# A change to a kernel

A Trainium2 kernel in Tile for eight cores. Each change is traced through the code before it is run; then its result is given, and at the end why.

## The inputs

From the reference program:

~~~python
kernel_name = 'mk_seq_preln_d1_jaxref_r4_a8d051'
~~~

The reference program's inputs, by name, type and shape, before any split over the cores:

~~~text
L0_attn_x: bfloat16 [4, 2048, 256]
L0_attn_ln_g: bfloat16 [256]
L0_attn_ln_b: bfloat16 [256]
L0_attn_h1_w1: bfloat16 [256, 1024]
L0_attn_h1_b1: bfloat16 [1024]
L0_attn_h1_w2: bfloat16 [1024, 256]
L0_attn_h1_b2: bfloat16 [256]
L0_attn_h2_w1: bfloat16 [256, 1024]
L0_attn_h2_b1: bfloat16 [1024]
L0_attn_h2_w2: bfloat16 [1024, 256]
L0_attn_h2_b2: bfloat16 [256]
L0_attn_fm_w1: bfloat16 [256, 1024]
L0_attn_fm_b1: bfloat16 [1024]
L0_attn_fm_w2: bfloat16 [1024, 256]
L0_attn_fm_b2: bfloat16 [256]
L0_ffn_routing_W: bfloat16 [8, 256]
L0_ffn_expert_bias: bfloat16 [8]
L0_ffn_sW1: bfloat16 [256, 128]
L0_ffn_sb1: bfloat16 [128]
L0_ffn_sW2: bfloat16 [128, 256]
L0_ffn_sb2: bfloat16 [256]
L0_ffn_rW1: bfloat16 [8, 256, 128]
L0_ffn_rb1: bfloat16 [8, 128]
L0_ffn_rW2: bfloat16 [8, 128, 256]
L0_ffn_rb2: bfloat16 [8, 256]
~~~

## The kernel

This version passes the check below.

~~~python
import numpy as np
import concourse.tile as tile
from concourse import bass, mybir
from concourse.libnrt import PhysicalAddress, get_dma_mask_from_physical, logical_to_physical_core_id
F32 = mybir.dt.float32
BF16 = mybir.dt.bfloat16
ACTF = mybir.ActivationFunctionType
ALU = mybir.AluOpType
ENG = mybir.EngineType
GROUPS = [list(range(8))]
EPS = 1e-5
NODE = 128
PHYS = [[logical_to_physical_core_id(lg, par, trn_type="TRN2") for lg in range(NODE)] for par in range(2)]
LOGICAL = [{ph: lg for lg, ph in enumerate(m)} for m in PHYS]
def input_shard_spec():
    return {"L0_attn_x": (("core_a", "core_b"), "hbm", None)}
def point_to_point(tc, cc, sem, dst_of, src, target_of, ranks_of):
    for arm in tc.SwitchCoreId([ENG.Pool], n=4 * NODE):
        par = arm.node_id_4 & 1
        lg = LOGICAL[par][arm.pa.phys]
        rank = lg % 8
        phys = lambda r: PHYS[par][lg - rank + r]
        t = target_of(rank)
        if t is not None:
            pa = PhysicalAddress.from_phys(phys(t))
            cc.remote_dma(dst_of(rank), src, remote_sem=sem, pid=pa.pnc, routing_id=arm.pa.rid,
                          dma_engine_mask=get_dma_mask_from_physical(phys(rank), phys(t)))
        else:
            cc.wait_entry_barrier(synchronizes=[src])
        senders = ranks_of(rank)
        if senders:
            inc = sum(bin(get_dma_mask_from_physical(phys(s), phys(rank))).count("1") for s in senders)
            cc.wait_inc(sem, inc, acquire=[dst_of(s) for s in senders])
def kernel(tc, ins, outs):
    nc = tc.nc
    x_d = ins["L0_attn_x"].rearrange("a t d -> (a t) d")
    out_d = outs[0].rearrange("b s d -> (b s) d")
    D, DI, T, NT, C, NC = 256, 1024, 1024, 8, 512, 2
    TPC = C // 128
    g = lambda k: ins["L0_" + k][:]
    with (
        tc.sbuf_pool(name="const", bufs=1) as cp,
        tc.sbuf_pool(name="work", bufs=2) as wp,
        tc.psum_pool(name="psum", bufs=1) as pp,
        tc.manual_schedule(engines={ENG.PE, ENG.Activation}),
    ):
        x_sb = cp.tile([128, NT, D], BF16, name="x_sb")
        def load_x(lo, hi, eng=None):
            (eng or nc.sync).dma_start(out=x_sb[:, lo:hi, :],
                                       in_=x_d[128 * lo : 128 * hi, :].rearrange("(j p) d -> p j d", p=128))
        load_x(0, 2)
        load_x(2, 4)
        load_x(4, 8)
        rows_a = cp.tile([12, 128], BF16, name="rows_a")
        def load_row(eng, r, k, n):
            eng.dma_start(out=rows_a[r : r + n, :], in_=g(k).rearrange("(n p) -> n p", p=128))
        nc.scalar.preload_act_table_set("gelu_and_others")
        load_row(nc.scalar, 0, "attn_ln_g", 2)
        load_row(nc.scalar, 2, "attn_ln_b", 2)
        load_row(nc.gpsimd, 4, "attn_h2_b1", 8)
        def follow(inst, behind):
            tc.add_manual_dep(inst.ins, behind.ins.name, mybir.DependencyInfo(mybir.DependencyClass.NoSync, mybir.DependencyReason.DATA))
            return inst
        w1, w2 = {}, {}
        def load_w1(nm):
            w1[nm] = cp.tile([128, 2, DI], BF16, name=f"w1_{nm}")
            nc.sync.dma_start(out=w1[nm][:], in_=g(f"attn_{nm}_w1").rearrange("(k p) n -> p k n", p=128))
        def load_w2(nm):
            w2[nm] = cp.tile([128, 8, D], BF16, name=f"w2_{nm}")
            nc.sync.dma_start(out=w2[nm][:], in_=g(f"attn_{nm}_w2").rearrange("(k p) n -> p k n", p=128))
        warm = cp.tile([128, C], BF16, name="warm")
        nc.vector.memset(warm[:], 0.0)
        ident = cp.tile([128, 128], BF16, name="ident")
        nc.gpsimd.memset(ident[:], 1.0)
        nc.gpsimd.affine_select(out=ident[:], in_=ident[:], pattern=[[-1, 128]], compare_op=ALU.is_equal,
                                fill=0.0, base=0, channel_multiplier=1)
        mhalf = cp.tile([128, 8], F32, name="mhalf")
        nc.gpsimd.memset(mhalf[:], -0.5)
        def ps_misc(shape, dt, name):
            return pp.tile(shape, dt, name=name, tag="misc", bufs=2)
        def ps_l1(name):
            return pp.tile([128, C], F32, name=name, tag="l1", bufs=4)
        def ps_acc(name):
            return pp.tile([128, 2, D], F32, name=name, tag="acc", bufs=2)
        wps = ps_misc([128, C], F32, "wps")
        ca_ps = ps_misc([128, 12], BF16, "ca_ps")
        for i in range(10):
            nc.tensor.matmul(wps[:], lhsT=warm[:, 0:128], rhs=warm[:], start=True, stop=True)
            if i == 7:
                nc.tensor.transpose(ca_ps[:], rows_a[:], ident[0:12, 0:12])
        ca = cp.tile([128, 12], F32, name="ca")
        load_w1("h2")
        def bcast(nm, vec):
            t = cp.tile([128, D], BF16, name=nm)
            nc.sync.dma_start(out=t[:], in_=vec.unsqueeze(0).to_broadcast([128, D]))
            return t
        load_w2("h2")
        g_bc = bcast("g_bc", g("attn_ln_g"))
        b_bc = bcast("b_bc", g("attn_ln_b"))
        h2b2_bc = bcast("h2b2_bc", g("attn_h2_b2"))
        NB = 28
        rows = cp.tile([NB, 128], BF16, name="rows")
        ofs = {}
        r = 0
        for k, n in (("attn_h1_b1", 8), ("attn_h1_b2", 2), ("attn_fm_b1", 8), ("ffn_sb1", 1), ("ffn_rb1", 8)):
            v = g(k)
            if len(v.shape) == 1:
                v = v.rearrange("(n p) -> n p", p=128)
            nc.sync.dma_start(out=rows[r : r + n, :], in_=v)
            ofs[k] = r
            r += n
        NB_USED = r
        rw_rows = cp.tile([8, D], BF16, name="rw_rows")
        nc.sync.dma_start(out=rw_rows[:], in_=g("ffn_routing_W"))
        load_w1("h1")
        load_w2("h1")
        fmb2_bc = bcast("fmb2_bc", g("attn_fm_b2"))
        pid = nc.sync.partition_id()
        load_w1("fm")
        load_w2("fm")
        ew1 = cp.tile([128, 2, 9, 128], BF16, name="ew1")
        for k in range(2):
            nc.sync.dma_start(out=ew1[:, k, 0:8, :], in_=g("ffn_rW1")[:, 128 * k : 128 * k + 128, :].rearrange("e p h -> p e h"))
        nc.sync.dma_start(out=ew1[:, :, 8, :], in_=g("ffn_sW1").rearrange("(k p) h -> p k h", p=128))
        ew2 = cp.tile([128, 9, D], BF16, name="ew2")
        nc.sync.dma_start(out=ew2[:, 0:8, :], in_=g("ffn_rW2").rearrange("e p d -> p e d"))
        nc.sync.dma_start(out=ew2[:, 8, :], in_=g("ffn_sW2"))
        eb2 = cp.tile([128, D], BF16, name="eb2")
        dmask = cp.tile([128, 128], BF16, name="dmask")
        ebias = cp.tile([128, 8], BF16, name="ebias")
        nc.sync.dma_start(out=ebias[:], in_=g("ffn_expert_bias").unsqueeze(0).to_broadcast([128, 8]))
        cf_pad = [cp.tile([128, TPC, 128], BF16, name=f"cf_pad{c}") for c in range(NC)]
        S_in = cp.tile([128, 2 * D], BF16, name="S_in")
        PIECES = [(0, 2), (2, 2), (4, 1), (5, 1), (6, 1), (7, 1)]
        every = [cp.tile([128, 7, n * D], BF16, name=f"every{j}") for j, n in PIECES]
        def clear_buffers(behind):
            follow(nc.vector.memset(S_in[:], 0.0), behind)
            for t in cf_pad:
                follow(nc.vector.memset(t[:], 0.0), behind)
                nc.vector.memset(t[:, :, 8:9], 1.0)
        def late_constants(behind):
            follow(nc.gpsimd.memset(dmask[:], 1.0), behind)
            nc.gpsimd.affine_select(out=dmask[:], in_=dmask[:], pattern=[[1, 128]], compare_op=ALU.is_ge,
                                    fill=0.0, base=0, channel_multiplier=-1)
            follow(nc.gpsimd.memset(eb2[:], 0.0), behind)
            nc.sync.dma_start(out=eb2[0:8, :], in_=g("ffn_rb2"))
            nc.sync.dma_start(out=eb2[8:9, :], in_=g("ffn_sb2").unsqueeze(0))
        def mean_var(src, name):
            n = len(src)
            mv = wp.tile([128, n, 2], F32, name="mv_" + name)
            for j, s in enumerate(src):
                st = wp.tile([128, 6], F32, name="st_" + name, bufs=4)
                nc.vector.bn_stats(out=st[:], in_=s)
                nc.vector.bn_aggr(out=mv[:, j, :], in_=st[:])
            return mv
        def stats(src, name):
            n = len(src)
            mv = mean_var(src, name)
            rs = wp.tile([128, n], F32, name="rs_" + name)
            nc.vector.tensor_scalar(out=rs[:], in0=mv[:, :, 1], scalar1=EPS, scalar2=None, op0=ALU.add)
            nc.gpsimd.tensor_tensor(out=rs[:], in0=rs[:], in1=mhalf[:, 0:n], op=ALU.pow)
            return mv, rs
        def norm(out, src, mean, rstd, eng=None):
            (eng or nc.vector).tensor_scalar(out=out, in0=src, scalar1=mean, scalar2=rstd, op0=ALU.subtract, op1=ALU.mult)
        evacs = []
        def transpose_cols(dst, src_tiles, lo, affine=False, on_act=()):
            w = 128 * len(src_tiles)
            for k in range(2):
                tp = ps_misc([128, C], BF16, "tp")
                for j, s in enumerate(src_tiles):
                    nc.tensor.transpose(tp[:, 128 * j : 128 * j + 128], s[:, 128 * k : 128 * k + 128], ident[:])
                o = dst[:, k, lo : lo + w]
                if k in on_act:
                    if affine:
                        nc.scalar.activation(out=o, in_=tp[:, 0:w], func=ACTF.Identity, scale=ca[:, k : k + 1], bias=ca[:, 2 + k : 3 + k])
                    else:
                        nc.scalar.copy(out=o, in_=tp[:, 0:w])
                elif affine:
                    evacs.append(nc.vector.tensor_scalar(out=o, in0=tp[:, 0:w], scalar1=ca[:, k : k + 1], scalar2=ca[:, 2 + k : 3 + k],
                                                         op0=ALU.mult, op1=ALU.add))
                else:
                    nc.vector.tensor_copy(out=o, in_=tp[:, 0:w])
        def keep_warm(n):
            ps = ps_l1("l1_w")
            for _ in range(n):
                nc.tensor.matmul(ps[:], lhsT=warm[:, 0:128], rhs=warm[:], start=True, stop=True)
        cols = cp.tile([128, NB], F32, name="cols")
        def col(k, i):
            if k == "attn_h2_b1":
                return ca[:, 4 + i : 5 + i]
            return cols[:, ofs[k] + i : ofs[k] + i + 1]
        def mlp_l1(nm, rhsT, c, h=None, lo=0, hi=C, hooks={}):
            if h is None:
                h = wp.tile([128, 9, C], BF16, name="h", bufs=3)
            for m in range(8):
                ps = ps_l1("l1")
                for k in range(2):
                    nc.tensor.matmul(ps[:, lo:hi], lhsT=w1[nm][:, k, 128 * m : 128 * m + 128], rhs=rhsT[:, k, c * C + lo : c * C + hi],
                                     start=(k == 0), stop=(k == 1))
                nc.scalar.activation(out=h[:, m, lo:hi], in_=ps[:, lo:hi], func=ACTF.Gelu, bias=col(f"attn_{nm}_b1", m))
                if m in hooks:
                    hooks[m]()
            return h
        def l2_pair(h, wt, jj, evac, ks=range(8), pre=None, between=None):
            ps = ps_acc("acc")
            for q in range(2):
                i = 2 * jj + q
                first = True
                if pre is not None:
                    pre(ps[:, q, :], i)
                    first = False
                for k in ks:
                    nc.tensor.matmul(ps[:, q, :], lhsT=h[:, k, 128 * i : 128 * i + 128], rhs=wt[:, k, :], start=first, stop=(k == ks[-1]))
                    first = False
                if q == 0 and between is not None:
                    between()
            evac(jj, ps)
        def l2_quad(h, wt, evac, ks=range(8), hooks={}):
            pss = [ps_acc("accq") for _ in range(2)]
            for k in ks:
                for i in range(TPC):
                    nc.tensor.matmul(pss[i // 2][:, i % 2, :], lhsT=h[:, k, 128 * i : 128 * i + 128], rhs=wt[:, k, :],
                                     start=(k == ks[0] and i % 2 == 0), stop=(k == ks[-1]), skip_group_check=True)
                if k in hooks:
                    hooks[k]()
            for jj in range(2):
                evac(jj, pss[jj])
        xh = cp.tile([128, NT, D], BF16, name="xh")
        n_tok = cp.tile([128, NT, D], BF16, name="n_tok")
        nT = cp.tile([128, 2, T], BF16, name="nT")
        xhb = cp.tile([128, NT, D], BF16, name="xhb")
        base = cp.tile([128, NT, D], BF16, name="base")
        mvx = cp.tile([128, NT, 2], F32, name="mvx")
        zs = {}
        rsx = {}
        def first_stats(lo, hi):
            n = hi - lo
            sts = []
            for j in range(lo, hi):
                sts.append(wp.tile([128, 6], F32, name="st_x", bufs=4))
                nc.vector.bn_stats(out=sts[-1][:], in_=x_sb[:, j, :])
            for j in range(lo, hi):
                nc.vector.bn_aggr(out=mvx[:, j, :], in_=sts[j - lo][:])
            rs = wp.tile([128, n], F32, name=f"rs_first{lo}", bufs=1)
            nc.vector.tensor_scalar(out=rs[:], in0=mvx[:, lo:hi, 1], scalar1=1.0 + EPS, scalar2=EPS * EPS, op0=ALU.mult, op1=ALU.add)
            rsx[lo] = rs
            return nc.gpsimd.tensor_tensor(out=rs[:], in0=rs[:], in1=mhalf[:, 0:n], op=ALU.pow)
        def first_norm(lo, hi):
            for i, j in enumerate(range(lo, hi)):
                z = wp.tile([128, D], BF16, name="z", bufs=8)
                norm(z[:], x_sb[:, j, :], mvx[:, j, 0:1], rsx[lo][:, i : i + 1])
                zs[j] = z
        def first_T(lo, hi):
            transpose_cols(nT, [zs[j] for j in range(lo, hi)], 128 * lo, True, on_act=(1,))
        def n_tokens(behind):
            for j in range(NT):
                follow(nc.gpsimd.tensor_tensor(out=n_tok[:, j, :], in0=zs[j][:], in1=g_bc[:], op=ALU.mult), behind)
                nc.gpsimd.tensor_tensor(out=n_tok[:, j, :], in0=n_tok[:, j, :], in1=b_bc[:], op=ALU.add)
        rs_xh = cp.tile([128, NT], F32, name="rs_xh")
        def xh_pow():
            nc.vector.tensor_scalar(out=rs_xh[:], in0=mvx[:, :, 1], scalar1=EPS, scalar2=None, op0=ALU.add)
            nc.gpsimd.tensor_tensor(out=rs_xh[:], in0=rs_xh[:], in1=mhalf[:, 0:NT], op=ALU.pow)
        def xh_norm():
            for j in range(NT):
                norm(xh[:, j, :], x_sb[:, j, :], mvx[:, j, 0:1], rs_xh[:, j : j + 1])
        def residuals():
            for j in range(NT):
                nc.gpsimd.tensor_tensor(out=xhb[:, j, :], in0=xh[:, j, :], in1=b_bc[:], op=ALU.add)
            for j in range(NT):
                nc.gpsimd.tensor_tensor(out=base[:, j, :], in0=x_sb[:, j, :], in1=xh[:, j, :], op=ALU.add)
                nc.gpsimd.tensor_tensor(out=base[:, j, :], in0=base[:, j, :], in1=fmb2_bc[:], op=ALU.add)
        W2t = cp.tile([128, NT, D], BF16, name="W2t", tag="W2t_out")
        W2T = cp.tile([128, 2, T], BF16, name="W2T")
        W1T = cp.tile([128, 2, T], BF16, name="W1T")
        w2_done = []
        def w2_evac(c):
            def f(jj, ps):
                j = TPC * c + 2 * jj
                w2_done.append(nc.vector.tensor_tensor(out=W2t[:, j : j + 2, :], in0=ps[:], in1=h2b2_bc[:].unsqueeze(1).to_broadcast([128, 2, D]), op=ALU.add))
            return f
        P = [cp.tile([128, 2, D], F32, name=f"P{i}") for i in range(3)]
        S_tot = cp.tile([128, 2 * D], BF16, name="S_tot")
        def state(u):
            ps = ps_acc("acc_s")
            for k in range(2):
                for i in range(2):
                    j = 2 * u + i
                    nc.tensor.matmul(ps[:, k, :], lhsT=W2t[:, j, 128 * k : 128 * k + 128], rhs=n_tok[:, j, :],
                                     start=(i == 0), stop=(i == 1))
            if u == 0:
                nc.vector.tensor_copy(out=P[0][:], in_=ps[:])
            elif u < 3:
                nc.vector.tensor_tensor(out=P[u][:], in0=ps[:], in1=P[u - 1][:], op=ALU.add)
            else:
                nc.vector.tensor_tensor(out=S_tot[:].rearrange("p (a b) -> p a b", a=2), in0=ps[:], in1=P[2][:], op=ALU.add)
        def w1_l2(h, c):
            pss = [ps_acc("acc_w1")[:].rearrange("p a b -> p (a b)") for _ in range(2)]
            def mm(m, k):
                nc.tensor.matmul(pss[m], lhsT=w2["h1"][:, k, 128 * m : 128 * m + 128], rhs=h[:, k, 0:C], start=(k == 0), stop=(k == 7))
            def evac(m):
                o = W1T[:, m, c * C : (c + 1) * C]
                nc.scalar.activation(out=o, in_=pss[m], func=ACTF.Identity, bias=col("attn_h1_b2", m))
            for m, ks in ((0, range(0, 6)), (1, range(0, 4)), (0, range(6, 8)), (1, range(4, 8))):
                for k in ks:
                    mm(m, k)
            evac(0)
            evac(1)
        gt = cp.tile([128, NT, D], BF16, name="gt")
        uT = cp.tile([128, 2, T], BF16, name="uT")
        Sp = [cp.tile([128, 2, D], BF16, name=f"Sp{i}") for i in range(4)]
        def attn_scores(c):
            W3 = {}
            pss = [ps_l1("l1_w3") for _ in range(2)]
            for k in range(2):
                for u in range(2):
                    for i in range(2):
                        j, w = TPC * c + 2 * u + i, 256 - 128 * i
                        nc.tensor.matmul(pss[u][:, 256 * i : 256 * i + w], lhsT=W2T[:, k, 128 * j : 128 * j + 128], rhs=W1T[:, k, 128 * j : 128 * j + w],
                                         start=(k == 0 and i == 0), stop=(k == 1), skip_group_check=True)
            for u in range(2):
                t = wp.tile([128, 3, 128], BF16, name="W3s", bufs=4)
                p3 = pss[u][:, 0:384].rearrange("p (a b) -> p a b", a=3)
                nc.vector.tensor_tensor(out=t[:, 0::2, :], in0=p3[:, 0::2, :], in1=dmask[:].unsqueeze(1).to_broadcast([128, 2, 128]), op=ALU.mult)
                nc.scalar.copy(out=t[:, 1, :], in_=p3[:, 1, :])
                W3[u] = t
            return W3
        def attn_out(c, W3):
            for jj in range(TPC // 2):
                ps = ps_acc("acc_t")
                j = TPC * c + 2 * jj
                for q in range(2):
                    for k in range(2):
                        nc.tensor.matmul(ps[:, q, :], lhsT=W1T[:, k, 128 * (j + q) : 128 * (j + q) + 128], rhs=Sp[2 * c + jj][:, k, :],
                                         start=(q == 0 and k == 0), stop=False, skip_group_check=True)
                for q in range(2):
                    for s in range(q + 1):
                        m = 2 if s == 1 else q
                        nc.tensor.matmul(ps[:, q, :], lhsT=W3[jj][:, m, :], rhs=n_tok[:, j + s, :], start=False, stop=(s == q), skip_group_check=True)
                nc.scalar.activation(out=gt[:, TPC * c + 2 * jj : TPC * c + 2 * jj + 2, :], in_=ps[:], func=ACTF.Gelu)
        us = {}
        def chain1(c, jj):
            j = TPC * c + 2 * jj
            mv, rs = stats([gt[:, j + i, :] for i in range(2)], "t")
            x1 = wp.tile([128, 2, D], BF16, name="x1", bufs=4)
            if c == 1 and jj == 1:
                tg = wp.tile([128, 2, D], BF16, name="tg", bufs=2)
                for i in range(2):
                    nc.vector.scalar_tensor_tensor(out=tg[:, i, :], in0=gt[:, j + i, :], scalar=mv[:, i, 0:1], in1=g_bc[:], op0=ALU.subtract, op1=ALU.mult)
                for i in range(2):
                    nc.vector.scalar_tensor_tensor(out=x1[:, i, :], in0=tg[:, i, :], scalar=rs[:, i : i + 1], in1=xhb[:, j + i, :], op0=ALU.mult, op1=ALU.add)
            else:
                for i in range(2):
                    norm(x1[:, i, :], gt[:, j + i, :], mv[:, i, 0:1], rs[:, i : i + 1])
                nc.vector.tensor_tensor(out=x1[:], in0=x1[:], in1=g_bc[:].unsqueeze(1).to_broadcast([128, 2, D]), op=ALU.mult)
                nc.vector.tensor_tensor(out=x1[:], in0=x1[:], in1=xhb[:, j : j + 2, :], op=ALU.add)
            mv, rs = stats([x1[:, i, :] for i in range(2)], "x1")
            for i in range(2):
                u = wp.tile([128, D], BF16, name="u", bufs=8)
                norm(u[:], x1[:, i, :], mv[:, i, 0:1], rs[:, i : i + 1])
                us[j + i] = u
        x2 = cp.tile([128, NT, D], BF16, name="x2")
        xnT = cp.tile([128, 2, T], BF16, name="xnT")
        xs = {}
        def x2_evac(c, behind=None):
            def f(jj, ps):
                j = TPC * c + 2 * jj
                t = nc.vector.tensor_tensor(out=x2[:, j : j + 2, :], in0=ps[:], in1=base[:, j : j + 2, :], op=ALU.add)
                if behind is not None:
                    follow(t, behind)
            return f
        def chain2(c, jj):
            j = TPC * c + 2 * jj
            mv, rs = stats([x2[:, j + i, :] for i in range(2)], "x2")
            for i in range(2):
                t = wp.tile([128, D], BF16, name="xn", bufs=8)
                norm(t[:], x2[:, j + i, :], mv[:, i, 0:1], rs[:, i : i + 1])
                xs[j + i] = t
        rwT = cp.tile([128, 2, 8], BF16, name="rwT")
        def router(c):
            lp = ps_misc([128, TPC, 8], F32, "lp")
            for i in range(TPC):
                j = TPC * c + i
                for k in range(2):
                    nc.tensor.matmul(lp[:, i, :], lhsT=xnT[:, k, 128 * j : 128 * j + 128], rhs=rwT[:, k, :], start=(k == 0), stop=(k == 1))
            lg = wp.tile([128, TPC, 8], F32, name="lg")
            nc.vector.tensor_tensor(out=lg[:], in0=lp[:], in1=ebias[:].unsqueeze(1).to_broadcast([128, TPC, 8]), op=ALU.add)
            sp = wp.tile([128, TPC, 8], F32, name="sp")
            nc.vector.tensor_scalar(out=sp[:], in0=lg[:], scalar1=20.0, scalar2=None, op0=ALU.min)
            nc.scalar.activation(out=sp[:], in_=sp[:], func=ACTF.Exp)
            nc.scalar.activation(out=sp[:], in_=sp[:], func=ACTF.Ln, bias=1.0)
            combined = nc.vector.scalar_tensor_tensor(out=sp[:], in0=sp[:], scalar=2.0 ** -64, in1=lg[:], op0=ALU.max, op1=ALU.max)
            nc.scalar.activation(out=sp[:], in_=sp[:], func=ACTF.Ln)
            act = wp.tile([128, TPC, 8], F32, name="act")
            nc.scalar.activation(out=act[:], in_=sp[:], func=ACTF.Exp, scale=0.5)
            m8 = wp.tile([128, TPC, 8], F32, name="m8")
            rep = wp.tile([128, TPC, 8], F32, name="rep")
            for i in range(TPC):
                nc.vector.max(out=m8[:, i, :], in_=lg[:, i, :])
            nc.vector.memset(m8[:, :, 2:8], -3.0e38)
            for i in range(TPC):
                nc.vector.match_replace(out=rep[:, i, :], in_to_replace=m8[:, i, :], in_values=lg[:, i, :], imm_value=-3.2e38)
            nc.vector.tensor_tensor(out=rep[:], in0=rep[:], in1=lg[:], op=ALU.not_equal)
            cfp = cf_pad[c][:].rearrange("p i (q e) -> p i q e", q=4)[:, :, :, 0:8]
            nc.vector.tensor_tensor(out=cfp, in0=act[:].unsqueeze(2).to_broadcast([128, TPC, 4, 8]),
                                    in1=rep[:].unsqueeze(2).to_broadcast([128, TPC, 4, 8]), op=ALU.mult)
            return combined
        def router_T(c):
            cp_ps = ps_misc([128, C], BF16, "cp_ps")
            for i in range(TPC):
                nc.tensor.transpose(cp_ps[:, 128 * i : 128 * i + 128], cf_pad[c][:, i, :], ident[:])
            cfT = wp.tile([128, C], BF16, name="cfT")
            nc.vector.tensor_copy(out=cfT[:], in_=cp_ps[:])
            return cfT
        EXPERTS = [8] + list(range(8))
        def moe_l1(c, e, silus, lo=0, hi=C):
            ps = ps_l1("l1_e")
            w = hi - lo
            for k in range(2):
                nc.tensor.matmul(ps[:, 0:w], lhsT=ew1[:, k, e, :], rhs=xnT[:, k, c * C + lo : c * C + hi], start=(k == 0), stop=(k == 1))
            b = col("ffn_sb1", 0) if e == 8 else col("ffn_rb1", e)
            nc.scalar.activation(out=silus[:, e, :], in_=ps[:, 0:w], func=ACTF.Silu, bias=b)
        def moe_scale(e, silus, cfT, lo=0, hi=C, on_pool=()):
            if e == 8:
                return
            bc = wp.tile([128, hi - lo], BF16, name=f"bc{hi - lo}", bufs=6)
            nc.vector.stream_shuffle(out=bc[:].bitcast(F32), in_=cfT[:, lo:hi].bitcast(F32), mask=[e] * 32)
            eng = nc.gpsimd if e in on_pool else nc.vector
            eng.tensor_tensor(out=silus[:, e, :], in0=silus[:, e, :], in1=bc[:], op=ALU.mult)
        out_sb = cp.tile([128, NT, D], BF16, name="out_sb", tag="W2t_out")
        out_v = out_d.rearrange("(r j p) d -> p r j d", r=8, p=128)
        def gather(cc, piece):
            j, n = PIECES[piece]
            point_to_point(tc, cc, cc.sems[1 + piece], lambda r: every[piece][:, r - 1, :],
                           out_sb[:, j : j + n, :].rearrange("p a b -> p (a b)"),
                           lambda r: 0 if r else None, lambda r: range(1, 8) if r == 0 else ())
            with tc.If(pid == 0):
                for q in range(n):
                    nc.sync.dma_start(out=out_v[:, 0, j + q, :], in_=out_sb[:, j + q, :])
                    nc.sync.dma_start(out=out_v[:, 1:8, j + q, :], in_=every[piece][:, :, q * D : (q + 1) * D])
        def moe_out(j, n, ps):
            nc.vector.tensor_tensor(out=out_sb[:, j : j + n, :], in0=ps, in1=x2[:, j : j + n, :], op=ALU.add)
        with tc.manual_schedule(engines={ENG.DVE, ENG.Pool}):
            first_stats(0, 2)
            first_stats(2, 4)
            first_norm(0, 2)
            nc.vector.tensor_copy(out=ca[:], in_=ca_ps[:])
            first_norm(2, 4)
            first_T(0, 4)
            first_stats(4, 6)
            last_pow = first_stats(6, 8)
            first_norm(4, 6)
            first_norm(6, 8)
            xh_pow()
            h2 = [mlp_l1("h2", nT, 0, hooks={6: lambda: first_T(4, 8)})]
            xh_norm()
        n_tokens(last_pow)
        clear_buffers(evacs[-1])
        late_constants(last_pow)
        h2.append(mlp_l1("h2", nT, 1))
        cols_ps = ps_misc([128, NB], BF16, "cols_ps")
        nc.tensor.transpose(cols_ps[:, 0:NB_USED], rows[0:NB_USED, :], ident[0:NB_USED, 0:NB_USED])
        nc.vector.tensor_copy(out=cols[:, 0:NB_USED], in_=cols_ps[:, 0:NB_USED])
        rwT_ps = ps_misc([128, 2, 8], BF16, "rwT_ps")
        for k in range(2):
            nc.tensor.transpose(rwT_ps[:, k, :], rw_rows[:, 128 * k : 128 * k + 128], ident[0:8, 0:8])
        nc.vector.tensor_copy(out=rwT[:], in_=rwT_ps[:])
        for jj in range(2):
            l2_pair(h2[0], w2["h2"], jj, w2_evac(0))
        h1 = [mlp_l1("h1", nT, 0)]
        for jj in range(2):
            l2_pair(h2[1], w2["h2"], jj, w2_evac(1))
        W2T_half = lambda lo: transpose_cols(W2T, [W2t[:, j, :] for j in range(lo, lo + 2)], 128 * lo, on_act=(0, 1))
        for u in range(4):
            state(u)
            if u < 3:
                W2T_half(2 * u)
        with tc.collective(replica_groups=GROUPS, shared_outs=[S_in[:]] + [e[:] for e in every], sems=1 + len(PIECES)) as cc:
            point_to_point(tc, cc, cc.sems[0], lambda r: S_in[:], S_tot[:],
                           lambda r: r + 1 if r % 2 == 0 else None, lambda r: (r - 1,) if r % 2 else ())
            w1_l2(h1[0], 0)
            W2T_half(6)
            residuals()
            W3a = attn_scores(0)
            nc.vector.tensor_copy(out=Sp[0][:].rearrange("p a b -> p (a b)"), in_=S_in[:])
            for u in range(3):
                nc.vector.tensor_tensor(out=Sp[u + 1][:], in0=S_in[:].rearrange("p (a b) -> p a b", a=2), in1=P[u][:], op=ALU.add)
            attn_out(0, W3a)
            h1.append(mlp_l1("h1", nT, 1))
            w1_l2(h1[1], 1)
            for jj in range(2):
                chain1(0, jj)
            uT_of = lambda j: transpose_cols(uT, [us[j + i] for i in range(2)], 128 * j, True, on_act=(1,))
            uT_of(0)
            W3b = attn_scores(1)
            uT_of(2)
            attn_out(1, W3b)
            hf = [mlp_l1("fm", uT, 0)]
            for jj in range(2):
                chain1(1, jj)
            l2_quad(hf[0], w2["fm"], x2_evac(0), hooks={5: lambda: uT_of(4), 7: lambda: (keep_warm(4), uT_of(6))})
            xnT_of = lambda c: lambda: transpose_cols(xnT, [xs[j] for j in range(TPC * c, TPC * c + TPC)], C * c, on_act=(1,) if c == 0 else (0, 1))
            for jj in range(2):
                chain2(0, jj)
            xnT_of = lambda c: transpose_cols(xnT, [xs[j] for j in range(TPC * c, TPC * c + TPC)], C * c, on_act=(1,))
            hf.append(mlp_l1("fm", uT, 1, hooks={6: lambda: xnT_of(0)}))
            nc.scalar.preload_act_table_set("natural_log_exp_and_others")
            combined = router(0)
            for jj in range(2):
                l2_pair(hf[1], w2["fm"], jj, x2_evac(1, combined))
                chain2(1, jj)
            hA = wp.tile([128, 9, C], BF16, name="h", bufs=3)
            H = C // 2
            hB = [wp.tile([128, 9, H], BF16, name="h_half", bufs=2) for _ in range(2)]
            cfT = [None, None]
            def moe_bias(c, ps, i, start):
                nc.tensor.matmul(ps, lhsT=cfT[c][:, 128 * i : 128 * i + 128], rhs=eb2[:], start=start, stop=False, skip_group_check=True)
            def moe_pair(jj, hooks={}):
                ps = ps_acc("acc_m")
                for k in EXPERTS:
                    for q in range(2):
                        i = 2 * jj + q
                        nc.tensor.matmul(ps[:, q, :], lhsT=hA[:, k, 128 * i : 128 * i + 128], rhs=ew2[:, k, :],
                                         start=(k == EXPERTS[0] and q == 0), stop=(k == EXPERTS[-1]), skip_group_check=True)
                    if k == EXPERTS[0]:
                        for q in range(2):
                            moe_bias(0, ps[:, q, :], 2 * jj + q, False)
                    if k in hooks:
                        hooks[k]()
                moe_out(2 * jj, 2, ps[:])
            moe_l1(0, EXPERTS[0], hA)
            cfT[0] = router_T(0)
            for e in EXPERTS[1:]:
                moe_l1(0, e, hA)
                moe_scale(e, hA, cfT[0], on_pool=(1, 3, 5))
                if e == 6:
                    xnT_of(1)
            nc.scalar.preload_act_table_set("natural_log_exp_and_others")
            moe_pair(0, hooks={1: lambda: router(1)})
            gather(cc, 0)
            lo_l1 = lambda n0, n1: [moe_l1(1, e, hB[0], 0, H) for e in EXPERTS[n0:n1]]
            lo_l1(0, 3)
            def cf_T():
                cfT[1] = router_T(1)
            moe_pair(1, hooks={3: cf_T})
            lo_l1(3, 9)
            for e in EXPERTS:
                moe_scale(e, hB[0], cfT[1], 0, H, on_pool=(1, 4))
            gather(cc, 1)
            def out_tile(i):
                ps = ps_acc("acc_f")
                moe_bias(1, ps[:, 0, :], i, True)
                for e in EXPERTS:
                    nc.tensor.matmul(ps[:, 0, :], lhsT=hB[i // 2][:, e, 128 * (i % 2) : 128 * (i % 2) + 128], rhs=ew2[:, e, :], start=False, stop=(e == EXPERTS[-1]), skip_group_check=True)
                moe_out(TPC + i, 1, ps[:, 0:1, :])
                gather(cc, 2 + i)
            def hi_l1(n0, n1):
                for e in EXPERTS[n0:n1]:
                    moe_l1(1, e, hB[1], H, C)
                    moe_scale(e, hB[1], cfT[1], H, C)
            hi_l1(0, 4)
            out_tile(0)
            hi_l1(4, 9)
            for i in range(1, TPC):
                out_tile(i)
~~~

## The check

Each version is built for the chip and then run in the instruction-level simulator with its race detector on. The run must end, and the outputs must be finite and agree with the reference within bounds. A version can fail by a data race, a semaphore race, a deadlock, NaN or inf, wrong values, a read of memory that it has not written, or a refusal by the build. The simulator fills memory that was never written with NaN and refuses most reads of bytes that still belong to an earlier tile. Tile gives a tile its slot at its first write; tiles of one tag take their slots in the order in which the code first writes them, while other ready work may be reordered; a deadlock over slots is found when the kernel is built.

## Change 1, to the kernel above

~~~diff
--- before.py
+++ after.py
@@ -157,8 +157,7 @@
             n = len(src)
             mv = mean_var(src, name)
             rs = wp.tile([128, n], F32, name="rs_" + name)
-            nc.vector.tensor_scalar(out=rs[:], in0=mv[:, :, 1], scalar1=EPS, scalar2=None, op0=ALU.add)
-            nc.gpsimd.tensor_tensor(out=rs[:], in0=rs[:], in1=mhalf[:, 0:n], op=ALU.pow)
+            nc.gpsimd.scalar_tensor_tensor(out=rs[:], in0=mv[:, :, 1], scalar=EPS, in1=mhalf[:, 0:n], op0=ALU.add, op1=ALU.pow)
             return mv, rs
         def norm(out, src, mean, rstd, eng=None):
             (eng or nc.vector).tensor_scalar(out=out, in0=src, scalar1=mean, scalar2=rstd, op0=ALU.subtract, op1=ALU.mult)
@@ -505,10 +504,12 @@
             hf.append(mlp_l1("fm", uT, 1, hooks={6: lambda: xnT_of(0)}))
             nc.scalar.preload_act_table_set("natural_log_exp_and_others")
             combined = router(0)
-            for jj in range(2):
-                l2_pair(hf[1], w2["fm"], jj, x2_evac(1, combined))
-                chain2(1, jj)
             hA = wp.tile([128, 9, C], BF16, name="h", bufs=3)
+            l2_pair(hf[1], w2["fm"], 0, x2_evac(1, combined))
+            chain2(1, 0)
+            moe_l1(0, EXPERTS[0], hA)
+            l2_pair(hf[1], w2["fm"], 1, x2_evac(1, combined))
+            chain2(1, 1)
             H = C // 2
             hB = [wp.tile([128, 9, H], BF16, name="h_half", bufs=2) for _ in range(2)]
             cfT = [None, None]
@@ -527,15 +528,20 @@
                     if k in hooks:
                         hooks[k]()
                 moe_out(2 * jj, 2, ps[:])
-            moe_l1(0, EXPERTS[0], hA)
             cfT[0] = router_T(0)
+            scale_a = lambda e: moe_scale(e, hA, cfT[0], on_pool=(1, 3, 5))
             for e in EXPERTS[1:]:
                 moe_l1(0, e, hA)
-                moe_scale(e, hA, cfT[0], on_pool=(1, 3, 5))
+                if e <= 2:
+                    scale_a(e)
                 if e == 6:
                     xnT_of(1)
             nc.scalar.preload_act_table_set("natural_log_exp_and_others")
-            moe_pair(0, hooks={1: lambda: router(1)})
+            def router_b():
+                router(1)
+                for e in range(3, 8):
+                    scale_a(e)
+            moe_pair(0, hooks={1: router_b})
             gather(cc, 0)
             lo_l1 = lambda n0, n1: [moe_l1(1, e, hB[0], 0, H) for e in EXPERTS[n0:n1]]
             lo_l1(0, 3)
~~~

### Trace

1. The hunks, in order.
   - `stats`: the DVE add and Pool pow become one `nc.gpsimd.scalar_tensor_tensor` with in0 `mv[:, :, 1]`, immediate EPS and in1 `mhalf[:, 0:n]`. It touches tags `rs_t`, `rs_x1`, `rs_x2` and the `mv_*` tiles.
   - After `router(0)`: the two-trip loop is unrolled. `hA` is created earlier, and `moe_l1(0, EXPERTS[0], hA)` goes between the two `l2_pair` calls. Tags: `h`, `l1`, `acc`.
   - Before the expert loop: the old `moe_l1(0, 8, hA)` is removed and a lambda `scale_a` is added. Only e <= 2 is scaled in the loop.
   - `moe_pair(0)`: hook 1 becomes `router_b`, which runs `router(1)` and then `scale_a(3..7)`. Tags: `misc`, `bc512`.

2. Arithmetic of the fused op. The file's own use in `chain1`, `op0=ALU.subtract, op1=ALU.mult` with `scalar=mv[:, i, 0:1]` and `in1=g_bc[:]`, fixes the form as (in0 op0 scalar) op1 in1. The new op is therefore (var + 1e-5) pow -0.5, which is what the two removed lines computed. The base is positive, since a variance is not negative. Here n is 2 in every caller (`range(2)`), and `mhalf` is [128, 8], so `mhalf[:, 0:2]` is in bounds and matches the [128, 2] shapes of out and in0.

3. Is the operation legal on Pool? All three tensors are in SBUF: `mv` and `rs` come from `wp`, `mhalf` from `cp`. The rule against GpSimd in PSUM is not met. All are fp32 and start at element-aligned addresses. Pow on Pool is already used by `first_stats` with the same `mhalf` operand. For the scalar-plus-tensor form on this engine, the Trainium skill does not say whether it is accepted; its refusals for that op concern differing start partitions of SBUF inputs, and here all start at 0. This remains an uncertainty of the build, with no printed line against it.

4. Ordering around the fused op. Removing the DVE add removes the DVE-to-Pool wait through `rs`. What replaces it? The Pool op reads `mv` directly, written by `nc.vector.bn_aggr(out=mv[:, j, :], ...)`; Tile records that as a read after write and emits the wait. The `norm` calls read `rs` on DVE after the Pool write, as before. The release of the `mv` slot depends on all accessors, so its life does not shrink below the Pool read. With two slots of `mv_x2` and `rs_x2`, the third call waits for the first call's readers, none of which depends on the third call.

5. The early `moe_l1(0, 8, hA)`. What does it read? `xnT[:, k, 0:512]` comes from the hook `xnT_of(0)` in the second fm `mlp_l1`, traced earlier and already read by `router(0)`. `ew1[:, k, 8, :]` is loaded by DMA near the top. The bias `col("ffn_sb1", 0)` sits in `cols`, written before the attention part. All bytes exist, and `moe_l1` itself is defined above this place.

6. The slot of `hA`. Tag `h` has three slots. First writes run h2[0], h2[1], h1[0], h1[1], hf[0], hf[1], hA. At the new first write, which is the Silu, hf[1] is still live because the second `l2_pair` has yet to read it. hf[0] was finished by `l2_quad`, and h1[1] by `w1_l2(h1[1], 1)`. The seventh tile needs only an earlier tile's slot, and those readers stand before it on PE. No wait on hf[1] is needed, so no cycle appears there.

7. PSUM around the early call. Tag `acc`: the two `accq` tiles are freed by `x2_evac(0)`, and the pairs of hf[1] take the two slots. Tag `l1`: the new l1_e tile takes one of four, freed by earlier Gelu reads that precede it on ACT. Bank use is 2 (misc) + 4 (l1) + 2 (acc) = 8, unchanged, since `[128, 2, D]` fp32 is exactly 2 KiB.

8. Can ACT and DVE lock here? ACT order is Exp, Ln, Ln, Exp of `router(0)`, then Silu for expert 8. The second Ln waits for `combined` on DVE, which waits for the first Ln and for `lg`. The evacuations carry `follow(t, behind)` after `combined`. PE does not need an evacuation before the Silu's matmuls, because both `acc` slots are free for the two pairs. `combined` does not depend on the Silu. The chain runs forward only.

9. Activation tables. Silu now follows `router(0)` with two matmul groups before it rather than four. It also came after the natural-log set in the old order, without a preload of its own. The Trainium skill states that the back end puts a load before each activation that needs one. Between the second preload and `router(1)`, no Silu is added, as `scale_a` uses no ScalarE.

10. Deferred scaling: does any matmul read an unscaled expert? In `moe_pair(0)`, EXPERTS is 8, 0, 1, 2, ..., 7.
    - k = 8, 0, 1: expert 8 takes no scale (`if e == 8: return`), and 0 and 1 were scaled in the loop.
    - k = 1: after its matmuls, `hooks[k]()` calls `router_b`, and the scales of 3, 4, 5, 6, 7 are traced.
    - k = 2: scaled in the loop.
    - k = 3 and k = 7: read after their scales in trace order, so Tile adds waits on DVE or Pool.
    - `moe_pair(1)` has `hooks={3: cf_T}` only, so nothing is scaled twice.
    
    Each of 0..7 is multiplied once.

11. The late-bound name `cfT[0]`. The lambda is defined after `cfT[0] = router_T(0)` and reads the entry at call time. `cf_T` sets only `cfT[1]`, later, and the `cfT` tag has two slots, so the first tile is not displaced.

12. Slots of `bc512`: six slots, eight tiles in order 0..7. Tile 6 waits for the product of an earlier expert, which depends on its shuffle and its Silu. All eight Silus are issued on ACT before `moe_pair(0)`, and none waits for a scale. PE at k = 3 waits for DVE; the DVE scales do not wait for PE's later matmuls. DVE work of `router(1)` needs `lp` matmuls, already issued in the hook before k = 2, and ACT Exp and Ln after the Silus.

13. Tag `misc`, two slots: lp of `router(0)`, cp_ps, the two tp tiles of `xnT_of(1)`, then lp of `router(1)`. The evacuations of tp are on DVE and ACT (`on_act=(1,)`), independent of any scale. The order of first writes on PE matches the printed order.

14. Pool and the collective. `gather(cc, 0)` holds Pool until peers arrive. Could a scale of expert 3 or 5 fall behind it? The gather sends `out_sb[:, 0:2, :]`, written by `moe_out`, which follows the k = 7 matmul of the pair and hence the k = 3 and k = 5 ones, so those Pool products must finish first.

15. Weighing. No unordered access, slot cycle, unscaled read or unwritten read turned up. The riskiest new access is k = 3..7 of `hA` after the deferred scale; `hooks[k]()` at k = 1, before the first of them, closes it. The remaining doubt is the build's view of the fused op on Pool. The forecast is a pass.

Verdict before the run: it passes the check (chance of passing: 79 in 100).

### Result

The version was refused by the build.

~~~text
ValueError: I-1475: Engine Pool is invalid for TensorScalarPtr instruction. Must be DVE. A scalar_tensor_tensor runs only on the Vector engine (DVE), and the compiler refuses the program. Use nc.vector.scalar_tensor_tensor
~~~

## Trying a fix

The message refuses engine Pool for the `TensorScalarPtr` instruction and names `scalar_tensor_tensor` as an op for DVE only. The kernel calls that op on `nc.gpsimd` in one place, the fused line that the change put in `stats`; every other call, in `chain1` and `router`, is on `nc.vector`. Step 3 left this open and found only that the operands are in SBUF and aligned, which does not settle the engine. A repair has to give (var + EPS) pow -0.5 through forms that the engines take. Moving the fused op to DVE would put `ALU.pow` on an engine where no printed line uses it. The DVE add followed by the Pool `tensor_tensor` pow is the form of `xh_pow`, in the passing version. Only this line goes back; the early `moe_l1` and the deferred scales stay.

~~~diff
--- before.py
+++ after.py
@@ -158,5 +158,6 @@
             mv = mean_var(src, name)
             rs = wp.tile([128, n], F32, name="rs_" + name)
-            nc.gpsimd.scalar_tensor_tensor(out=rs[:], in0=mv[:, :, 1], scalar=EPS, in1=mhalf[:, 0:n], op0=ALU.add, op1=ALU.pow)
+            nc.vector.tensor_scalar(out=rs[:], in0=mv[:, :, 1], scalar1=EPS, scalar2=None, op0=ALU.add)
+            nc.gpsimd.tensor_tensor(out=rs[:], in0=rs[:], in1=mhalf[:, 0:n], op=ALU.pow)
             return mv, rs
         def norm(out, src, mean, rstd, eng=None):
~~~

Both restored instructions passed the build in the first version, and no Pool `scalar_tensor_tensor` is left. The tile count and slots do not change. The refusal could have hidden a fault in the moved work: the new order of `hA`, or eight `bc512` tiles over six slots with five scales after `router(1)`. Each slot's earlier readers stand before its next writer, and each product precedes its matmul, so a pass is likely. Chance of passing: 88 in 100.

The patched version passed the check.

The run confirms that the build accepts the restored pair in `stats`, and that the early `moe_l1` and the deferred scales pass together with it. It tests neither of these moves alone, and the patched version was not run on a chip. The patch cures the fault and adds no order beyond the old DVE-to-Pool wait. It gives up the change's fusion of add and pow. No other printed place needs mending.

## Why change 1 failed

The case turns on which engine accepts the instruction form, and the rule comes from the build's message: the form with one scalar and two tensors belongs to the Vector engine alone. Memory, dtype, shape and arithmetic cannot make it legal on Pool. Before the change, `stats` kept within the rule because its add was a `tensor_scalar` on DVE and its pow a plain `tensor_tensor` on Pool. The build stopped before simulation, so the failing run judged no ordering or value.

On a chip. The build refuses this version, so no program exists and nothing reaches a chip.

The trace in hindsight. Step 3 reached the deciding question and left it open; the forecast of a pass was built on that gap. It took the pow in `first_stats` as support. That precedent is `nc.gpsimd.tensor_tensor`, a different instruction: it shows that the ALU operation works on Pool, not that the form with a scalar and two tensors is accepted there. Step 2 leaned on `chain1` for the operand order, and that call is `nc.vector.scalar_tensor_tensor`. In the kernel before the change that form appears on DVE alone, which was a warning and not proof. Step 15 named the doubt, yet ranked the deferred scale above it as the riskiest access; the patched version passed with the deferred scale in place.

Step 14 is wrong to take the wait for peers' data in `gather(cc, 0)` as holding Pool: `cc.wait_inc(sem, inc, acquire=...)` by default executes nothing and holds no engine. Its data order, from the products through `moe_out` to the send, stands. Step 12 names the wrong engine for the direct wait at k = 3: expert 3 is in `on_pool=(1, 3, 5)`, so PE waits there for the product on Pool, which in turn waits for the shuffle on DVE. Neither slip bears on the refusal.

To carry over. When a change fuses two instructions and moves the result to another engine, check that this very instruction form is accepted on that engine: a matching ALU operation in another form on Pool does not license `scalar_tensor_tensor` there.
